# A change to a kernel

A Trainium2 kernel in raw Bass. Each change is traced through the code before it is run; then its result is given, and at the end why.

## The inputs

From the reference program:

~~~python
kernel_name = 'mk_gnn_preln_d4_gnn_r16_7fd9a1'
~~~

The reference program's inputs, by name, type and shape:

~~~text
x: float32 [6250, 256]
src: int32 [100000]
dst: int32 [100000]
edge_type_2: int32 [100000]
L0_gnn_W_in: float32 [256, 256]
L0_gnn_b_in: float32 [256]
L0_gnn_W_agg: float32 [3, 256, 256]
L0_gnn_W_self: float32 [3, 256, 256]
L0_gnn_b_hid: float32 [3, 256]
L0_gnn_W_out: float32 [256, 256]
L0_gnn_b_out: float32 [256]
L1_gnn_W: float32 [256, 256]
L1_gnn_att_src: float32 [8, 32]
L1_gnn_att_dst: float32 [8, 32]
L1_gnn_bias: float32 [256]
L1_gnn_gamma: float32 [256]
L1_gnn_beta: float32 [256]
L2_gnn_W0: float32 [256, 256]
L2_gnn_b0: float32 [256]
L2_gnn_g0: float32 [256]
L2_gnn_beta0: float32 [256]
L2_gnn_W1: float32 [256, 256]
L2_gnn_b1: float32 [256]
L2_gnn_g1: float32 [256]
L2_gnn_beta1: float32 [256]
L3_gnn_W_rel: float32 [2, 256, 256]
L3_gnn_b_rel: float32 [2, 256]
L3_gnn_W_ih: float32 [1024, 256]
L3_gnn_b_ih: float32 [1024]
L3_gnn_b_hh: float32 [1024]
L3_gnn_W1: float32 [128, 256]
L3_gnn_b1: float32 [128]
L3_gnn_W2: float32 [128, 128]
L3_gnn_b2: float32 [128]
L3_gnn_W3: float32 [256, 128]
L3_gnn_b3: float32 [256]
~~~

## The kernel

This version passes the check below. Parts that the changes do not touch are left out, as marked.

~~~python
from contextlib import ExitStack
import concourse.bass as bass
from concourse import mybir
F32 = mybir.dt.float32
F32R = mybir.dt.float32r
I32 = mybir.dt.int32
I16 = mybir.dt.int16
BF16 = mybir.dt.bfloat16
ALU = mybir.AluOpType
ACT = mybir.ActivationFunctionType
AX = mybir.AxisListType.X
P = 128
LN_EPS = 1e-5
SLOPE = 0.2
def build(nc, io, out):
    N, D = io["x"].shape
    E = io["src"].shape[0]
    HEADS, DH = io["L1_gnn_att_src"].shape
    T = -(-N // P)
    NP = T * P
    C = -(-E // P)
    STEPS = C + T - 1
# ... lines 23 to 28 stand in the diff
    K = T // B
    assert K * B == T
    GW = D + HEADS
    NODE = 14
    assert 2 * NP <= 1 << NODE
    LAST = N - (T - 1) * P
    H2 = D // 2
    Q = D // P
    DG = 8
    FOLD = P // DG
    J = NP // FOLD
    assert J * FOLD == NP
    C2 = C // 2
    assert C2 * 2 == C
    PAIR = 2 * P
    BLOCKS = NP // DG
    MEETS = C2 + BLOCKS - 1
    SB2 = -(-MEETS // P)
    ROWS3 = 3 * J
    assert MEETS <= ROWS3 <= SB2 * P
# ... lines 49 to 52 left out
    assert (C2 - 1) // PART <= MORE
    PARTS = BLOCKS + MORE
    AT_ONCE = 8
    KT = PARTS * DG // P
    assert KT * P == PARTS * DG
    GT = 7
    NG = T // GT
    assert NG * GT == T
    COLS = GT * P
    SIZES = [3, 2] * 9 + [3, 3]
    assert sum(SIZES) == KT
    NC = len(SIZES)
    SLABS = 4
    assert NC % SLABS == 0
    FIRST_OF = [sum(SIZES[:c]) for c in range(NC)]
    ctx = ExitStack()
    with ctx:
# ... lines 70 to 97 left out
        SPARE = T
        idx_rel = sb("idx_rel", [P, SB * P], I16)
# ... lines 100 to 102 left out
        READ, WROTE, WRITE, ROWS = range(4)
        TW = 4
        turn_row = sb("turn_row", [1, TURNS * TW], I16)
        step_row = sb("step_row", [1, STEPS], I16)
        left_row = sb("left_row", [1, 4 * T], I16)
        wbuf = sb("wbuf", [P, Q, 1152])
# ... lines 109 to 137 left out
        s_hT = sb("s_hT", [P, Q, P])
        s_u = sb("s_u", [P, 2, Q, P])
        with ExitStack() as scope:
# ... lines 141 to 149 left out
            with ExitStack() as early:
# ... lines 151 to 166 left out
                turn_tmp = sb("turn_tmp", [1, 4, TURNS + T + 1], scope=early)
# ... lines 168 to 200 left out
        with ExitStack() as scope:
            ring = sb("ring", [P, U, GW], scope=scope)
            onehot = sb("onehot", [P, 2 * U, P], scope=scope)
            onehot_t = sb("onehot_t", [P, HALF, P], scope=scope)
            idx_slot = sb("idx_slot", [P, 2 * U], I32, scope=scope)
# ... lines 206 to 214 left out
            hT = sb("hT", [P, B * Q, P], scope=scope)
            tbuf = sb("tbuf", [P, B, GW], scope=scope)
            xb = sb("xb", [P, B, D], scope=scope)
# ... lines 218 to 220 left out
        homes = [ring[:, 0:HALF, :], ring[:, HALF:U, :], tbuf[:, B - HALF:B, :],
# ... lines 222 to 226 left out
        BANK_T, BANK_P = 5, 6
        GB = HALF
# ... lines 229 to 253 left out
        W, R, NLOADS = {}, {}, {}
# ... lines 255 to 264 left out
        W1_AT = 4 * D
        w2 = onehot_t[:, 0, :]
        w3 = hT[:, 2 * Q:3 * Q, :].rearrange("p q c -> p (q c)")
        bias_at = [D + n for n in (0, 4 * Q, 8 * Q, 8 * Q + 1)]
        b_ih, b_hh, b_1, b_2 = (pbuf[:, a:a + n] for a, n in zip(bias_at, (4 * Q, 4 * Q, 1, 1)))
        NLOADS["fi"] += 7
        fi_sums, fi_state, fi_1, fi_2 = hbuf[:, 0, :], hbuf[:, 1, :], hbuf[:, 2, 0:P], hbuf[:, 3, 0:P]
        fi_i, fi_g, fi_o, fi_cell, fi_3 = (xb[:, n, :] for n in range(5))
        b_rel = pbuf[:, 4 * D:4 * D + 2 * Q]
# ... lines 274 to 280 left out
        def params(dma, ph):
            done = sem(ph + "_params")
            ws, rs = LOADS[ph]
            for name, ap in ws:
                n = ap.shape[1]
                dma(wbuf[:, :, W[ph, name]:W[ph, name] + n], ap.rearrange("(q p) n -> p q n", p=P)).then_inc(done, 16)
# ... lines 287 to 291 left out
        BEFORE = ["in", "l0", "l1", "ga", "s0"]
# ... lines 293 to 335 left out
        ONCE = {"dve_made": [("pads_set", 1), ("consts", 1), ("rec2", 1), ("rec_by_dst", 1), ("bound2", 1), ("last_rec2_read", 1), ("bound2_read", 1),
                             ("chunk_i2", 1), ("blocks", 1), ("to_rows", 1), ("rows2_f", 2), ("more_rows", 1), ("bound", 1), ("bound_read", 1),
                             ("chunk_i", 1), ("tile_i", 1), ("edge_f", 2), ("turn_row", 1), ("tables_done", 1), ("deg_out", 1), ("w_att", 2 * Q),
# ... lines 339 to 360 left out
        def by_groups(eng, group):
            with eng.Fori(0, NG // 2) as i:
# ... lines 363 to 369 left out
        GAT, FI = range(2)
        HALVES, FIRST, FINAL = STEPS // HALF, 2, 4
        GAT_TURNS = (HALVES - FIRST - FINAL) // 4
        assert FIRST + 4 * GAT_TURNS + FINAL == HALVES
# ... lines 374 to 385 left out
        for g in ("gat", "fi"):
            for r in range(HOMES):
                loads = 16 * -(-(HALVES - r) // HOMES)
# ... lines 389 to 391 left out
                else:
                    share(g, f"rows{r}", f"gathered_half{r}", loads * HALF)
            if g == "gat":
                for r in range(GT):
                    share("x", f"again{r}", f"stream{r}", 16 * 2)
                share("x", "more_again", "x_rows_more", 32 * 2)
        def by_halves(eng, half, tiles=None):
            def run(n0, count, at):
                got = tiles(n0, count) if tiles else None
                for m in range(count):
                    n = n0 + m
                    half(n, (at + m) % 4, *([got[m]] if tiles else []))
            run(0, FIRST, 0)
            with eng.Fori(0, GAT_TURNS) as i:
                run(i * 4 + FIRST, 4, FIRST)
            run(HALVES - FINAL, FINAL, HALVES - FINAL)
        TAIL = 3
        BY_TURNS = T - TAIL
        LAYERS = ["1", "2", "3"]
# ... lines 411 to 416 stand in the diff
                with eng.Fori(0, BY_TURNS) as m:
                    if regs:
                        eng.load(regs, left_row[0:1, bass.ds(m * 4 + first, len(regs))])
                    slot(m + TURNS, *([eng.snap(r, min_val=0, max_val=BY_TURNS if first else SPARE + n) for n, r in enumerate(regs)] if regs else [None, None]))
            with eng.Else():
                skip()
            for j in range(TAIL):
                slot(TURNS + BY_TURNS + j, BY_TURNS + j, BY_TURNS + j)
        def batches(eng, step):
            with eng.Fori(0, K - 1) as k:
                step(k, True)
            step(K - 1, False)
        BUILD = 24
        assert BUILD % AT_ONCE == 0 and BUILD % 6 == 0 and MEETS % 2 == 0 and (T - 1) * BUILD <= MEETS <= T * BUILD
        def by_meets(eng, turn):
            turn(0, BUILD)
            with eng.Fori(1, T - 1) as t:
                turn(t, BUILD)
            turn(T - 1, MEETS - (T - 1) * BUILD)
        @block.sync
        def _(sp):
            def rows(ap, k):
                return tiled(ap)[:, bass.ds(k * B, B), :]
            def tile_rows(ap, t):
                return tiled(ap)[:, bass.ds(t, 1), :]
# ... lines 442 to 472 left out
            to_regs = [sp.alloc_register(f"sp_to{n}") for n in range(AT_ONCE)]
# ... lines 474 to 476 left out
            def build(t, steps):
                for s in range(steps):
                    if s % AT_ONCE == 0:
                        count = min(AT_ONCE, steps - s)
                        sp.load(to_regs[0:count], to_i[0:1, bass.ds(t * BUILD + s, count)])
                    if s == 10 and not (isinstance(t, int) and t == T - 1):
# ... lines 483 to 490 left out
                    to = sp.snap(to_regs[s % AT_ONCE], min_val=0, max_val=PARTS + AT_ONCE - 1)
                    sp.dma_start(blocks_of[bass.ds(to, 1), :, :].rearrange("o p j -> p o j"),
# ... lines 493 to 503 left out
            def table_after(p, b):
                tiles, ph = (b + 1) * GT, BEFORE[p]
                sp.wait_ge(*ev(ph + "_tab0", 16 + 16 * ((tiles + 1) // 2)))
                sp.wait_ge(*ev(ph + "_tab1", 16 + 16 * (tiles // 2)))
                table_in(p, b)
            def slab_in(p, k, c, i=None):
# ... lines 510 to 512 left out
                cols = bass.ds((k if i is None else i + k) * COLS, COLS)
                sp.dma_start(slab[:, c % SLABS, 0:SIZES[c], :].bitcast(F32),
                             tiled(adj[0:PARTS * DG, :])[:, FIRST_OF[c]:FIRST_OF[c] + SIZES[c], cols]).then_inc(sem(f"slab{c % SLABS}"), 16)
            def dense(p):
# ... lines 517 to 526 left out
                with sp.Fori(0, NG - 2) as i:
# ... lines 528 to 559 left out
            sp.wait_ge(*ev("mm", U + STEPS))
# ... lines 561 to 569 left out
            slot_regs = [sp.alloc_register(f"sp_slot{n}") for n in range(2)]
            out_t = out[0:(T - 1) * P, :].rearrange("(t p) c -> p t c", p=P)
            def result(n, tile, where, at):
                sp.dma_start(rb[:, 0:1, :], tiled(res_end)[:, bass.ds(tile, 1), :]).then_inc(sem(where + "_res"), 16)
                sp.wait_ge(*ev(where + "_res", at))
                sp.sem_inc(sem("slot_res"), 1)
                sp.wait_ge(*ev("fi_y", n + 1))
                if isinstance(tile, int) and tile == T - 1:
                    sp.dma_start(out[(T - 1) * P:N, :], tbuf[0:LAST, 0, 0:D]).then_inc(sem(where + "_out"), 16)
                else:
                    sp.dma_start(out_t[:, bass.ds(tile, 1), :], tbuf[:, 0:1, 0:D]).then_inc(sem(where + "_out"), 16)
                sp.wait_ge(*ev(where + "_out", at))
                sp.sem_inc(sem("slot_out"), 1)
            sp.wait_ge(*ev("x3_all_out", 1))
            with sp.Fori(0, TURNS) as i:
                sp.load(slot_regs[0:1], turn_row[0:1, bass.ds(i * TW + ROWS, 1)])
                result(i, sp.snap(slot_regs[0], min_val=0, max_val=BY_TURNS), "turns", i * 16 + 16)
            def left_result(n, tile, *_):
                if isinstance(n, int):
                    result(n, tile, "turns", 16 * (n - BY_TURNS + 1))
                else:
                    result(n, tile, "left", n * 16 + 16 * (1 - TURNS))
# ... lines 592 to 594 left out
            more_slots(sp, slot_regs[0], left_result, no_results, slot_regs[0:1], 2)
        @block.gpsimd
        def _(pool):
            halves = [pool.alloc_register(f"pool_half{r}") for r in range(HOMES)]
# ... lines 599 to 608 left out
            for n, e in enumerate(sorted(set(sum((TILE_STORES[ph] for ph in AFTER), [])))):
                nc.gpsimd.dma_start(spare[n:n + 1, :], zrows[0:1, :]).then_inc(sem("tile_" + e), 16)
            pool.wait_ge(*ev("chunk_i2", 1))
            for s in range(SB2):
                nc.gpsimd.indirect_dma_start(
                    out=rows2[:, s, :], out_offset=None, in_=recs2,
                    in_offset=bass.IndirectOffsetOnAxis(ap=chunk_i[:, s:s + 1], axis=0)).then_inc(sem("rows2"), 16)
            pool.wait_ge(*ev("chunk_i", 1))
            for s in range(SB):
                nc.gpsimd.indirect_dma_start(
                    out=edge_rows[:, s, :], out_offset=None, in_=recs,
                    in_offset=bass.IndirectOffsetOnAxis(ap=chunk_i1[:, s:s + 1], axis=0)).then_inc(sem("edge_rows"), 16)
            def build(t, steps):
                for s in range(steps):
                    if not isinstance(t, int) or t * BUILD + s >= 4:
                        pool.wait_ge(*ev("degrees", t * BUILD + (s - 3)))
                    nc.gpsimd.tensor_tensor(ends_fold[:, s % 4, :], fold[:], ends_all[:, bass.ds(t * BUILD + s, 1)].broadcast_to([P, FOLD]),
# ... lines 626 to 628 left out
            def tile_rows(ap, t):
                return tiled(ap)[:, bass.ds(t, 1), :]
# ... lines 631 to 636 left out
            def more_rows_in(p):
                for e in range(2):
                    nc.gpsimd.indirect_dma_start(
                        out=X[:, T + e, :].bitcast(F32), out_offset=None, in_=tables[TABLE_OF[p]],
                        in_offset=bass.IndirectOffsetOnAxis(ap=idx_more[:, e:e + 1], axis=0)).then_inc(sem(x_more(p)), 16)
# ... lines 642 to 696 left out
            def gathers(g):
                tab = (gat_table, rel_table)[g]
                def gather(n, r):
                    pool.wait_ge(*ev("idx_ready", n + (HALVES * g + 1)))
                    pool.reg_add(halves[r], halves[r], 1)
                    for u in range(HALF):
                        to = homes[r][:, u, :] if g == GAT else homes[r][:, u, 0:D]
                        nc.gpsimd.indirect_dma_start(
                            out=to, out_offset=None, in_=tab,
                            in_offset=bass.IndirectOffsetOnAxis(ap=idx_slot[:, r * HALF + u:r * HALF + u + 1], axis=0)
# ... lines 707 to 721 left out
            for r in range(2):
                nc.gpsimd.dma_start(b_rel[:, r * Q:(r + 1) * Q], io["L3_gnn_b_rel"][r].rearrange("(q p) -> p q", p=P),
# ... lines 724 to 732 left out
            def messages(k):
                for j in range(GT):
# ... lines 735 to 740 left out
                    nc.gpsimd.dma_start(rel_tiles[:, :, bass.ds(t, 1), :].rearrange("p r o c -> p r (o c)"),
# ... lines 742 to 748 left out
            nc.gpsimd.dma_start(wbuf[:, :, W1_AT:W1_AT + H2], io["L3_gnn_W1"].rearrange("(q p) n -> p q n", p=P)).then_inc(done, 16)
            nc.gpsimd.dma_start(w2, io["L3_gnn_W2"]).then_inc(done, 16)
            nc.gpsimd.dma_start(w3, io["L3_gnn_W3"]).then_inc(done, 16)
            for to, of in ((b_ih, io["L3_gnn_b_ih"]), (b_hh, io["L3_gnn_b_hh"]), (b_1, io["L3_gnn_b1"]), (b_2, io["L3_gnn_b2"])):
# ... lines 753 to 758 left out
            gathers(FI)
            pool.wait_ge(*ev("idx_ready", sum((pool.snap(r) for r in halves[1:]), pool.snap(halves[0]))))
        @block.tensor
        def _(pe):
            regs = [pe.alloc_register(f"pe_tile{u}") for u in range(4 * HALF)]
            def cols(at, n):
                return lambda q: wbuf[:, q, at:at + n]
            def transposed(ps, src):
                for q in range(Q):
                    last = nc.tensor.transpose(ps[:, q * P:(q + 1) * P], src[:, q * P:(q + 1) * P], ident[:])
                return last
            def product(ps, n, w):
                for q in range(Q):
                    last = nc.tensor.matmul(ps[:, 0:n], s_hT[:, q, :], w(q), start=(q == 0), stop=(q == Q - 1))
# ... lines 773 to 789 left out
                def f(t):
                    pe.wait_ge(*ev(ph + "_h", t + 2))
                    pe.wait_ge(*ev(ph + "_own", t + 1))
                    transposed(PS2, src).then_inc(sem(ph + "_T"), 1)
                return f
            def rows_P(ph):
                def f(t):
                    pe.wait_ge(*ev(ph + "_hT", t + 2))
                    pe.wait_ge(*ev(ph + "_lo", t + 1))
                    product(PS1, D, cols(W[ph, "agg"], D)).then_inc(sem(ph + "_P1"), 1)
                    product(PS2, D, cols(W[ph, "self"], D)).then_inc(sem(ph + "_P2"), 1)
# ... lines 801 to 828 left out
            def s1_U(t):
                pe.wait_ge(*ev("s1_hT", t + 2))
                pe.wait_ge(*ev("s1_v0", t + 1))
                for r, ps in enumerate((PS1, PS2)):
                    at = W["s1", f"R{r}"]
                    for b in range(Q):
                        for q in range(Q):
                            last = nc.tensor.matmul(ps[:, b * P:(b + 1) * P], wbuf[:, q, at + b * P:at + (b + 1) * P], s_hT[:, q, :],
                                                    start=(q == 0), stop=(q == Q - 1))
                    last.then_inc(sem(f"s1_P{r + 1}"), 1)
            def s1_V(t):
                for r, ps in enumerate((PS1, PS2)):
                    at = W["s1", f"R{r}"]
                    pe.wait_ge(*ev("s1_u1", t + 2))
                    for q in range(Q):
                        last = nc.tensor.matmul(ps, s_u[:, r, q, :], wbuf[:, q, at:at + D], start=(q == 0), stop=(q == Q - 1))
# ... lines 845 to 848 left out
            def dense(p, k0, i, ph, tile, pace):
                at_row = {}
                if ph:
                    for j in range(GT):
                        for after, stage in STAGES[ph]:
                            at_row.setdefault(min(pace * j + after, KT - 1), []).append((stage, tile(j)[0]))
                for c in range(NC):
                    for u in range(SIZES[c]):
                        d = FIRST_OF[c] + u
                        for stage, t in at_row.get(d, ()):
                            stage(t)
# ... lines 860 to 874 left out
            def passes(p):
# ... lines 876 to 878 left out
                if ph == "l2":
                    pe.wait_ge(*ev("w_att", 2 * Q))
                with pe.Fori(0, NG // 2) as i:
                    dense(p, 1, i, ph, tiles_of(0, i), GT)
                    dense(p, 2, i, ph, tiles_of(1, i), GT)
            def final_tiles(ph):
                for j in range(GT):
                    for after, stage in STAGES[ph]:
                        stage(tiles_of(NG - 1)(j)[0])
# ... lines 888 to 929 left out
            def build(t, steps):
                stages = {8: in_T1, 10: in_P1, 14: in_T2, 16: in_P2}
                for s in range(steps):
                    n, static = t * BUILD + s, isinstance(t, int)
                    if s in stages:
                        stages[s](t)
# ... lines 936 to 944 left out
            def degrees(t, s):
                pe.wait_ge(*ev("ends_fold", t * BUILD + (s + 1)))
                pe.wait_ge(*ev("staged", t * BUILD + (s + 1)))
                static = isinstance(t, int)
# ... lines 949 to 971 left out
            def step_tiles(n, count):
                nc.tensor.load(regs[0:count * HALF], step_row[0:1, bass.ds(n * HALF, count * HALF)])
                return [regs[m * HALF:(m + 1) * HALF] for m in range(count)]
            def logits(n, tiles):
                pe.wait_ge(*ev("oh_t", n + 1))
                if not (isinstance(n, int) and n == 0):
                    pe.wait_ge(*ev("z_less", n))
                for v in range(HALF):
                    last = nc.tensor.matmul(ps_log[:, v, :], onehot_t[:, v, :],
                                            dst_tab[:, bass.ds(nc.tensor.snap(tiles[v], min_val=0, max_val=T - 1), 1), :].rearrange("p t h -> p (t h)"),
                                            start=True, stop=True)
                last.then_inc(sem("log_mm"), 1)
            def gat_half(n, r, tiles):
                ahead = not isinstance(n, int) or n + 2 < HALVES
# ... lines 986 to 992 left out
                if ahead:
                    logits(n + 2, tiles)
            for n in range(2):
                onehots_T(n, n)
                logits(n, step_tiles(n, 1)[0])
            by_halves(pe, gat_half, lambda n, count: step_tiles(n + 2, count) if not isinstance(n, int) or n + 2 + count <= HALVES else
                       step_tiles(n + 2, count - 2) + [None] * 2)
            for bank, (name, items, at) in enumerate((("bs", 1, lambda t, j: acc[:, bass.ds(t, 1), 0:D].rearrange("p t c -> p (t c)")),
                                                      ("bv", B, lambda t, j: hbuf[:, j, :]))):
                def sums(k):
                    for j in range(B):
                        pe.wait_ge(*ev(name + "_rows", k * items + (j + 1 if items > 1 else 1)))
                        first, final = (isinstance(k, int) and k == m and j == n for m, n in ((0, 0), (K - 1, B - 1)))
# ... lines 1006 to 1008 left out
                with pe.Fori(1, K - 1) as k:
# ... lines 1010 to 1015 left out
            def ga_P(k, j):
                pe.wait_ge(*ev("ga_hT", k * B + (FREE + j + 1)))
                pe.wait_ge(*ev("ga_own_next", k * B + (j + 1)))
                for q in range(Q):
                    last = nc.tensor.matmul(psum[:, 4 + j % BANKS, 0:D], hT[:, j * Q + q, :], wbuf[:, q, W["ga", "W0"]:W["ga", "W0"] + D],
                                            start=(q == 0), stop=(q == Q - 1))
                last.then_inc(sem("ga_P"), 1)
            pe.wait_ge(*ev("ga_params", 16 * NLOADS["ga"]))
            with pe.Fori(0, K) as k:
# ... lines 1025 to 1032 left out
            def slot_T(n):
                pe.wait_ge(*ev("fi_sums", n + 1))
                pe.wait_ge(*ev("slot_hT", n + 1))
                pe.wait_ge(*ev("slot_taken", 2 * n + 1 if isinstance(n, int) else n * 2 + 1))
                transposed(psum[:, BANK_T, :], fi_sums).then_inc(sem("slot_T"), 1)
            def gates_P(bank, gates, b, unit):
                def f(n, *_):
                    if b == 0:
                        pe.wait_ge(*ev("slot_hT", n + 2))
                        pe.wait_ge(*ev("slot_taken", n * 2 + 1))
                    at = gates[b // Q] * D + b % Q * P
                    for q in range(Q):
                        last = nc.tensor.matmul(psum[:, bank, b * P:(b + 1) * P], wbuf[:, q, at:at + P], hT[:, q, :],
                                                start=(q == 0), stop=(q == Q - 1))
                    if b == len(gates) * Q - 1:
                        last.then_inc(sem("slot_P"), 1)
                return f
            def layer_P(unit, pairs, cols_n):
                def f(n, *_):
                    if unit == "1":
                        pe.wait_ge(*ev("fi_state", n + 1))
                    pe.wait_ge(*ev("layer_taken", layer_count(n, unit)))
                    for q, (a, b) in enumerate(pairs):
# ... lines 1056 to 1069 stand in the diff
                        pe.wait_ge(*ev("onehot", i * U + (ONEHOTS[FI] + u + 1)))
                        pe.wait_ge(*ev("summed", i * U + (STEPS + u + 1)))
# ... lines 1072 to 1085 stand in the diff
                    for n, name in enumerate(["slot_T"] + ["slot_P"] * 2 + ["layer_P"] * len(LAYERS)):
# ... lines 1087 to 1100 stand in the diff
                def f(t):
                    act.wait_ge(*ev(f"{ph}_{name}", t + 2))
                    act.wait_ge(*ev(f"{ph}_{hT_free[0]}", t + hT_free[1]))
                    nc.scalar.copy(s_hT[:, :, :].rearrange("p q c -> p (q c)"), ps).then_inc(sem(f"{ph}_h{name}"), 1)
                return f
            def high(ph, ps, stored, parity, place):
                act.wait_ge(*ev(f"{ph}_tab{parity}", place * 16 + 16))
                nc.scalar.copy(s_tab[:, parity, 0:D], ps).then_inc(sem(ph + "_hi"), 1)
            for a, to in enumerate((edge_col, edge_key)):
                for h in range(2):
                    act.wait_ge(*ev("rows2_T", 2 * a + h + 1))
                    for f in range(0, SB2, 4):
                        n = min(4, SB2 - f)
                        last = nc.scalar.copy(to[:, h, f * P:(f + n) * P], psT[:, f:f + n, :].rearrange("p f c -> p (f c)"))
                    last.then_inc(sem("rows2_T_read"), 1)
            for a, to in enumerate((keep_all, ends_all)):
                act.wait_ge(*ev("all_rows", a + 1))
                last = nc.scalar.copy(to[:].rearrange("p (b j) -> p b j", b=3), psum[:, 0:3, 0:J])
                last.then_inc(sem("all_rows_read"), 1)
            for a, to in enumerate((idx_rel, node_loc)):
# ... lines 1121 to 1135 left out
            def key_squares(t, m):
                for s in range(2 * m, 2 * m + 2):
                    for h in range(2):
                        last = nc.scalar.activation(key_sq[:, m % 3, s % 2, h, :], iota_row[:], ACT.Square,
                                                    bias=edge_key[:, h, bass.ds(t * BUILD + s, 1)], scale=-1.0)
                last.then_inc(sem("key_sq"), 1)
            def build(t, steps):
                stages = {2: in_sd, 4: in_h, 5: taken_T("in", "T1", PS2_IN, ("P3", 1)), 8: taken_T("in", "T2", PS2_IN, ("P1", 2)), 9: in_hi}
                for m in range(steps // 2):
                    n, static = t * (BUILD // 2) + m, isinstance(t, int)
                    if m in stages:
                        stages[m](t)
# ... lines 1148 to 1197 left out
            def put_indices(n, r, g, idx):
                static = isinstance(n, int) and n < 4
                act.wait_ge(*ev("mm", U + STEPS * g if static else n * HALF + (U + STEPS * g - 3 * HALF)))
                nc.scalar.copy(idx_slot[:, r * HALF:(r + 1) * HALF], idx[:, bass.ds(n * HALF, HALF)]).then_inc(sem("idx_ready"), 1)
# ... lines 1202 to 1210 left out
            def gat_half(n, r):
                for ahead, f in ((3, lambda: put_indices(n + 3, (r + 3) % 4, GAT, idx_by_dst)), (2, lambda: take_onehots(n + 2)),
                                 (1, lambda: weights(n + 1, (r + 1) % 4))):
                    if not isinstance(n, int) or n + ahead < HALVES:
# ... lines 1215 to 1223 left out
            def squares(k):
                act.wait_ge(*ev("bv_dev", k + 1))
                for j in range(B):
                    if not isinstance(k, int):
# ... lines 1228 to 1230 left out
            with act.Fori(1, K) as k:
# ... lines 1232 to 1239 left out
            with act.Fori(0, K) as k:
# ... lines 1241 to 1246 left out
                for j in range(B):
                    act.wait_ge(*ev("ga_T", k * B + (j + 1)))
                    nc.scalar.copy(hT[:, j * Q:(j + 1) * Q, :].rearrange("p q c -> p (q c)"), psum[:, j % BANKS, 0:Q * P]).then_inc(sem("ga_hT"), 1)
# ... lines 1250 to 1279 left out
            def s1(tile, k0, i):
# ... lines 1281 to 1285 left out
                for j in range(GT):
# ... lines 1287 to 1291 left out
                    for r, ps in enumerate((PS1, PS2)):
                        act.wait_ge(*ev("s1_P2", t + 2))
                        act.wait_ge(*ev("s1_P4", t + 1))
                        for q in range(Q):
                            last = nc.scalar.activation(s_u[:, r, q, :], ps[:, q * P:(q + 1) * P], ACT.Relu, bias=b_rel[:, r * Q + q:r * Q + q + 1])
# ... lines 1297 to 1308 left out
            left = act.alloc_register("act_left")
            columns = iter(range(64))
            def slot_take_T(n, *_):
                act.wait_ge(*ev("slot_T", n + 1))
                nc.scalar.copy(hT[:, 0:Q, :].rearrange("p q c -> p (q c)"), psum[:, BANK_T, 0:Q * P]).then_inc(sem("slot_hT"), 1)
            def fi_tanh(n, *_):
                act.wait_ge(*ev("fi_cell", n + 1))
                nc.scalar.activation(fi_cell, fi_cell, ACT.Tanh).then_inc(sem("fi_tanh"), 1)
            def gates(unit, bank, kinds):
                def f(n, *_):
                    act.wait_ge(*ev("slot_P", n * 2 + (1 if unit == "ig" else 2)))
                    for b, (gate, func, to) in enumerate(kinds):
                        for m in range(Q):
                            last = nc.scalar.activation(to[:, m * P:(m + 1) * P], psum[:, bank, (b * Q + m) * P:(b * Q + m + 1) * P], func,
                                                        bias=b_ih[:, gate * Q + m:gate * Q + m + 1])
                    last.then_inc(sem("slot_taken"), 1)
                return f
            def layer(unit, to, b):
                def f(n, *_):
# ... lines 1328 to 1342 stand in the diff
                with act.Fori(1, TURNS // 2 - 1) as i:
                    turn(i * 2, 0)
# ... lines 1345 to 1373 stand in the diff
            once_n = [0]
            def once(ins):
                once_n[0] += 1
                then(ins, "dve_once", once_n[0])
            def shifted(to, of, bits, op=ALU.logical_shift_left):
                once(V.tensor_scalar(to, of, bits, None, op0=op))
            def copied(to, of):
                return V.tensor_scalar(to, of, 1.0, None, op0=ALU.mult)
            V.memset(zeros[:], 0.0)
            V.memset(edges[:, 0:2, :], NP - 1)
            V.memset(edges[:, 2, :], 0)
            V.memset(zrows, 0.0).then_inc(sem("pads_set"), 1)
            starts = iter(range(64, 192))
            for names, value in (([f"tile_{e}" for e in sorted(set(sum(TILE_EVENTS.values(), [])))], 1),
                                 (("sp_tab0", "sp_own_out0"), 16),
                                 (("slot_hT", "slot_taken", "slot_out", "layer_taken"), 1)):
                for e in names:
                    at = next(starts)
                    V.memset(carrier[:, at:at + 1], 0.0).then_inc(sem(e), value)
            V.memset(turn_row[:], 0)
            V.memset(block_row[:], 0.0)
            V.memset(ones[:], 1.0).then_inc(sem("mm"), U)
            V.memset(carrier[:, 5:6], 0.0).then_inc(sem("summed"), GB)
# ... lines 1397 to 1513 left out
            n = TURNS + BY_TURNS
# ... lines 1515 to 1517 left out
            once(V.tensor_scalar(come_t[:, 0:TURNS], tile_row[:, 0:STEPS].rearrange("p (t u) -> p t u", u=U)[:, :, 0],
                                 float(BY_TURNS), None, op0=ALU.min))
            once(V.tensor_tensor_scan(done_t[:, 1:n + 1], all_ones[0:1, 0:n], come_t, 0.0, op0=ALU.add, op1=ALU.min))
            same, read = tiles_same[:, 0:n], tiles_read[:, 0:n]
            once(V.tensor_tensor(same, done_t[:, 0:n], done_t[:, 1:n + 1], ALU.is_equal))
            once(V.tensor_scalar(read, done_t[:, 0:n], -1.0, float(SPARE), op0=ALU.mult, op1=ALU.add))
            once(V.tensor_tensor(read, read, same, ALU.mult))
            once(V.tensor_tensor(read, read, done_t[:, 0:n], ALU.add))
            once(V.tensor_tensor(same, same, read, ALU.add))
            left_of = left_row[0:1, 0:4 * BY_TURNS].rearrange("p (m e) -> p m e", e=4)
            turns_of = turn_row[0:1, :].rearrange("p (t e) -> p t e", e=TW)
            for e, (at, tiles) in enumerate(((READ, read), (WRITE, same), (ROWS, done_t[:, 0:n]))):
                once(V.tensor_copy(turns_of[:, :, at], tiles[:, 0:TURNS]))
                once(V.tensor_copy(left_of[:, :, e], tiles[:, TURNS:n]))
            once(V.tensor_copy(turns_of[:, 1:TURNS, WROTE], same[:, 0:TURNS - 1]))
            then(V.tensor_copy(left_row[0:1, 4 * T - 1:4 * T], done_t[:, TURNS:TURNS + 1]), "turn_row")
            dve.wait_ge(*ev("edge_T_read", 2))
            once(V.tensor_scalar(idx_by_dst[:], idx_rel[:], float(NP), float(-NP), op0=ALU.is_ge, op1=ALU.mult))
            once(V.tensor_tensor(idx_by_dst[:], idx_by_dst[:], idx_rel[:], ALU.add))
# ... lines 1537 to 1571 left out
            def hot_columns(t, s):
                n, static = t * BUILD + s, isinstance(t, int)
                if not static or n >= 4:
                    dve.wait_ge(*ev("meet_mm", t * BUILD + (s - 3)))
                for h in range(2):
                    V.tensor_scalar(hot_j[:, s % 4, h, :], iota_j[:], edge_col[:, h, bass.ds(n, 1)], None, op0=ALU.is_equal).then_inc(sem("hot_j"), 1)
            def build(t, steps):
                stages = {0: in_stats, 1: in_moments, 2: in_variance, 6: in_scale, 7: in_shift, 12: in_h0, 20: in_rows}
                for s in range(steps):
                    n, static = t * BUILD + s, isinstance(t, int)
                    if s in stages:
                        stages[s](t)
# ... lines 1584 to 1590 left out
                    V.scalar_tensor_tensor(out=staged[:, s % AT_ONCE, :], in0=staged[:, (s - 1) % AT_ONCE, :].bitcast(F32),
                                           scalar=keep_all[:, bass.ds(n, 1)], in1=psum[:, s % 4, 0:J],
# ... lines 1593 to 1610 left out
            def mean_and_own(p, tile, k0, i, j):
# ... lines 1612 to 1616 left out
                V.scalar_tensor_tensor(out=g_x[:, j, :], in0=g_x[:, j, :], scalar=rdeg[:, bass.ds(t, 1)],
# ... lines 1618 to 1645 left out
            for a, name in enumerate(("att_src", "att_dst")):
                for q in range(Q):
                    once(V.tensor_tensor(s_xn[:], wbuf[:, q, wg:wg + D], row("l2", name), ALU.mult))
                    then(V.tensor_reduce(wbuf[:, q, wg + D + a * HEADS:wg + D + (a + 1) * HEADS], heads(s_xn[:]),
                                         axis=AX, op=ALU.add), "w_att", a * Q + q + 1)
            def l2(tile, k0, i):
                sums(2, tile, k0, i)
                mean_and_own(2, tile, k0, i, 0)
                for j in range(GT):
# ... lines 1655 to 1668 left out
                    at = bass.ds(t, 1)
# ... lines 1670 to 1684 left out
            def make_onehots(step, u):
                V.tensor_tensor(onehot[:, u:u + HALF, :], iota_row[:].unsqueeze(1).broadcast_to([P, HALF, P]),
                                node_loc[:, bass.ds(step, HALF)].unsqueeze(2).broadcast_to([P, HALF, P]),
                                ALU.is_equal).then_inc(sem("onehot"), HALF)
            def add_sums(step, g, bank, tile, w, wait=True):
                if wait:
                    dve.wait_ge(*ev("mm", step + (U + STEPS * g + 1)))
                dve.wait_ge(*ev("summed", step + (GB + STEPS * g)))
                a = acc[:, bass.ds(V.snap(tile, min_val=0, max_val=T - 1), 1), 0:w].rearrange("p t c -> p (t c)")
                V.tensor_tensor(a, a, psum[:, bank, 0:w], ALU.add).then_inc(sem("summed"), 1)
            def step_tiles(n, count):
                V.load(regs[0:count * HALF], step_row[0:1, bass.ds(n * HALF, count * HALF)])
                return [regs[m * HALF:(m + 1) * HALF] for m in range(count)]
            def gat_logits(n, r):
                if not isinstance(n, int) or n > 0:
# ... lines 1700 to 1706 left out
            def gat_half(n, r, tiles):
                first = isinstance(n, int) and n == 0
                dve.wait_ge(*ev("edge_w", n + 1))
                if not first:
                    dve.wait_ge(*ev("mm", n * HALF + U))
                for v in range(HALF):
                    if not first:
                        add_sums((n - 1) * HALF + v, GAT, v, tiles[v], GW, wait=False)
                    V.tensor_tensor(heads(homes[r][:, v, 0:D]), heads(homes[r][:, v, 0:D]),
                                    homes[r][:, v, D:GW].unsqueeze(2).broadcast_to([P, HEADS, DH]), ALU.mult).then_inc(sem("msg"), 1)
                if not isinstance(n, int) or n + 1 < HALVES:
                    gat_logits(n + 1, (r + 1) % 4)
                if not isinstance(n, int) or n + 3 < HALVES:
# ... lines 1720 to 1724 left out
            def last_tiles(n, count):
                if isinstance(n, int) and n == 0:
                    return [None] + step_tiles(0, count - 1)
                return step_tiles(n - 1, count)
            by_halves(dve, gat_half, last_tiles)
            for v, tile in enumerate(step_tiles(HALVES - 1, 1)[0]):
                add_sums((HALVES - 1) * HALF + v, GAT, v, tile, GW)
            dve.wait_ge(*ev("summed", GB + STEPS))
# ... lines 1733 to 1742 left out
            with dve.Fori(0, K) as k:
                t = bass.ds(k * B, B)
# ... lines 1745 to 1754 left out
            def deviations(k):
                t = bass.ds(k * B, B)
                if not isinstance(k, int):
# ... lines 1758 to 1760 left out
            with dve.Fori(1, K) as k:
# ... lines 1762 to 1769 left out
            def ga_x2(k, j):
                n = k * B + (j + 1)
                then(V.tensor_tensor(xb[:, j, :], acc[:, bass.ds(k * B + j, 1), 0:D].rearrange("p t c -> p (t c)"), bn_a[:], ALU.mult),
# ... lines 1773 to 1851 left out
            by_groups(dve, s1)
            dve.wait_ge(*ev("fi_params", 16 * NLOADS["fi"]))
            V.tensor_tensor(b_ih, b_ih, b_hh, ALU.add).then_inc(sem("fi_bias"), 1)
            summed_at = [None]
            columns = iter(range(16, 64))
            def fi_take_sums(n, r, w):
                dve.wait_ge(*ev("summed", summed_at[0]))
                copied(fi_sums, acc[:, bass.ds(r, 1), 0:D].rearrange("p t c -> p (t c)")).then_inc(sem("fi_sums"), 1)
            def fi_cells(n, r, w):
                dve.wait_ge(*ev("slot_taken", n * 2 + 2))
                V.tensor_tensor(fi_cell, fi_i, fi_g, ALU.mult).then_inc(sem("fi_cell"), 1)
            def fi_states(n, r, w):
                dve.wait_ge(*ev("fi_tanh", n + 1))
                dve.wait_ge(*ev("slot_taken", n * 2 + 3))
                V.tensor_tensor(fi_state, fi_o, fi_cell, ALU.mult).then_inc(sem("fi_state"), 1)
            def fi_result(n, r, w):
                dve.wait_ge(*ev("layer_P", layer_count(n, "3")))
                dve.wait_ge(*ev("slot_out", n + 1))
                V.tensor_tensor(fi_3, psum[:, BANK_LAYERS, 0:D], row("fi", "b3"), ALU.add).then_inc(sem("layer_taken"), 1)
# ... lines 1871 to 1908 stand in the diff
    import numpy as _np
    import concourse.bacc as _bacc
    from concourse import mybir as _mybir
    from concourse.bass_utils import run_bass_kernel_spmd as _run
    nc = _bacc.Bacc("TRN2", target_bir_lowering=False, num_devices=1)
    arrays, io = {}, {}
    for name, value in inputs.items():
        a = _np.asarray(value)
        if name in _TRANSPOSED:
            a = a.swapaxes(-1, -2)
        a = _np.ascontiguousarray(a)
        arrays["in_" + name] = a
        io[name] = nc.dram_tensor("in_" + name, a.shape, _mybir.dt.from_np(a.dtype), kind="ExternalInput").ap()
    out = nc.dram_tensor("out_x", inputs["x"].shape, _mybir.dt.float32, kind="ExternalOutput").ap()
    build(nc, io, out)
    return _run(nc, [arrays], core_ids=[0]).results[0]["out_x"]
~~~

## The check

Each version is built for the chip and then run in the instruction-level simulator with its race detector on. The run must end, and the outputs must be finite and agree with the reference within bounds. A version can fail by a data race, a semaphore race, a deadlock, NaN or inf, wrong values, a read of memory that it has not written, or a refusal by the build. The simulator fills memory that was never written with NaN and refuses most reads of bytes that still belong to an earlier tile. The race detector takes semaphore waits and drains, with what follows from them, as order. Queue order serves between TensorE's matmuls and transposes, except in the row-tile case below; on another engine it does not order a compute instruction's write after an earlier compute instruction's read, whatever the distance. It also counts as data races, when nothing orders them, two engines on one PSUM bank and 32-partition quadrant, reads included; two matmuls from different row tiles of one tiling mode into one bank and quadrant; and two Pool instructions in which different Q7 cores both read or both write the same 16 partitions, the cores being counted from each operand's start partition. A wait on an engine's compute instruction covers its earlier compute instructions. Most reads of SBUF or PSUM bytes last written under another tensor's name are refused, padding included.

## Change 1, to the kernel above

~~~diff
--- before.py
+++ after.py
@@ -23,6 +23,7 @@
     U = 10
     HALF = U // 2
     TURNS = STEPS // U
+    assert TURNS % 2 == 1
     assert TURNS * U == STEPS
     SB = -(-(STEPS + HALF) // P)
     B = 7
@@ -411,6 +412,17 @@
         BANK_LAYERS = 7
         def layer_count(n, unit):
             return n * len(LAYERS) + (LAYERS.index(unit) + 1)
+        def at_unit(stages, i, u):
+            for at, stage in stages:
+                behind, unit = divmod(at, U)
+                n = i - behind if behind else i
+                if unit == u and not (isinstance(n, int) and not 0 <= n < TURNS):
+                    yield n, stage
+        def after_turns(stages, *args):
+            for i in range(TURNS, TURNS + 3):
+                for u in range(U):
+                    for n, stage in at_unit([s for s in stages if s[0] // U], i, u):
+                        stage(n, *args)
         def more_slots(eng, reg, slot, skip, regs=None, first=0):
             eng.load([reg], left_row[0:1, 4 * T - 1:4 * T])
             with eng.If(eng.snap(reg) < BY_TURNS):
@@ -1056,14 +1068,12 @@
                         last = nc.tensor.matmul(psum[:, BANK_LAYERS, 0:cols_n], a, b, start=(q == 0), stop=(q == len(pairs) - 1))
                     last.then_inc(sem("layer_P"), 1)
                 return f
-            def edge_pass(front, back):
+            def edge_pass(stages):
                 pe.wait_ge(*ev("fi_params", 16 * NLOADS["fi"]))
-                def turn(i, lag, r0):
+                def turn(i, r0):
                     for u in range(U):
-                        if u in front:
-                            front[u](i)
-                        if lag > 0 and u in back:
-                            back[u](i - 1)
+                        for n, stage in at_unit(stages, i, u):
+                            stage(n)
                         r, v = r0 + u // HALF, u % HALF
                         if r < 2 or v == 0:
                             pe.wait_ge(*ev(home(FI, r, v), landed(i * 2 + u // HALF, r)))
@@ -1072,14 +1082,13 @@
                         nc.tensor.matmul(psum[:, u % GB, 0:D], onehot[:, u, :], homes[r][:, v, 0:D],
                                          start=True, stop=True).then_inc(sem("mm"), 1)
                 for i in range(2):
-                    turn(i, i, 2 * i)
+                    turn(i, 2 * i)
                 with pe.Fori(1, TURNS // 2) as i:
-                    turn(i * 2, 1, 0)
-                    turn(i * 2 + 1, 1, 2)
+                    turn(i * 2, 0)
+                    turn(i * 2 + 1, 2)
                 for i in range(TURNS // 2 * 2, TURNS):
-                    turn(i, 1, i % 2 * 2)
-                for u in sorted(back):
-                    back[u](TURNS - 1)
+                    turn(i, i % 2 * 2)
+                after_turns(stages)
                 def skip():
                     pe.wait_ge(*ev("layer_taken", 1 + layer_count(TURNS - 1, LAYERS[-1])))
                     pe.wait_ge(*ev("slot_taken", 1 + 2 * TURNS))
@@ -1087,14 +1096,13 @@
                         nc.tensor.matmul(psum[:, 7, 511 - n:512 - n], ident[:], ident[:, 0:1], start=True,
                                          stop=True).then_inc(sem(name), BY_TURNS)
                 def all_of(n, *tiles):
-                    for stage in (front, back):
-                        for u in sorted(stage):
-                            stage[u](n)
+                    for at, stage in stages:
+                        stage(n)
                 more_slots(pe, regs[0], all_of, skip)
-            edge_pass({1: slot_T} | {3 + b: gates_P(BANK_P, (0, 2), b, "ig") for b in range(2 * Q)}
-                      | {3 + 2 * Q + b: gates_P(BANK_T, (3,), b, "o") for b in range(Q)},
-                      {4: layer_P("1", [(wbuf[:, q, W1_AT:W1_AT + H2], fi_state[:, q * P:(q + 1) * P]) for q in range(Q)], P),
-                       6: layer_P("2", [(w2, fi_1)], P), 8: layer_P("3", [(fi_2, w3)], D)})
+            edge_pass([(4, slot_T)] + [(6 + b, gates_P(BANK_P, (0, 2), b, "ig")) for b in range(2 * Q)]
+                      + [(U + b, gates_P(BANK_T, (3,), b, "o")) for b in range(Q)]
+                      + [(U + 5, layer_P("1", [(wbuf[:, q, W1_AT:W1_AT + H2], fi_state[:, q * P:(q + 1) * P]) for q in range(Q)], P)),
+                         (U + 8, layer_P("2", [(w2, fi_1)], P)), (2 * U + 2, layer_P("3", [(fi_2, w3)], D))])
         @block.scalar
         def _(act):
             def taken_T(ph, name, ps, hT_free):
@@ -1328,15 +1336,15 @@
                     act.wait_ge(*ev("layer_P", layer_count(n, unit)))
                     nc.scalar.activation(to, psum[:, BANK_LAYERS, 0:P], ACT.Relu, bias=b).then_inc(sem("layer_taken"), 1)
                 return f
-            def edge_pass(idx, slot, counts):
+            def edge_pass(idx, stages, counts):
                 for n in range(4):
                     put_indices(n, n, FI, idx)
                 def turn(i, at):
-                    for h in range(2):
-                        for behind, f in slot[h]:
-                            if not isinstance(i, int) or i >= behind:
-                                f(i - behind)
-                        if not isinstance(i, int) or 2 * i + 4 + h < HALVES:
+                    for u in range(U):
+                        for n, stage in at_unit(stages, i, u):
+                            stage(n)
+                        h = u // HALF
+                        if u % HALF == HALF - 1 and (not isinstance(i, int) or 2 * i + 4 + h < HALVES):
                             put_indices(i * 2 + (4 + h), at + h, FI, idx)
                 for i in range(2):
                     turn(i, i % 2 * 2)
@@ -1345,29 +1353,25 @@
                     turn(i * 2 + 1, 2)
                 for i in range(TURNS // 2 * 2 - 2, TURNS):
                     turn(i, i % 2 * 2)
-                for behind, f in slot[0] + slot[1]:
-                    if behind:
-                        f(TURNS - behind)
+                after_turns(stages)
                 def skip():
                     act.wait_ge(*ev("layer_taken", 1 + layer_count(TURNS - 1, LAYERS[-1])))
                     for name, times in counts:
                         at = next(columns)
                         nc.scalar.copy(act_carrier[:, at:at + 1], part[:]).then_inc(sem(name), BY_TURNS * times)
                 def all_of(n, *tiles):
-                    for now in range(2):
-                        for behind, f in slot[0] + slot[1]:
-                            if behind == now:
-                                f(n)
+                    for at, stage in stages:
+                        stage(n)
                 more_slots(act, left, all_of, skip)
-            edge_pass(idx_rel, ([(1, fi_tanh), (0, slot_take_T)],
-                                [(1, layer("1", fi_1, b_1)), (0, gates("ig", BANK_P, ((0, ACT.Sigmoid, fi_i), (2, ACT.Tanh, fi_g)))),
-                                 (1, layer("2", fi_2, b_2)), (0, gates("o", BANK_T, ((3, ACT.Sigmoid, fi_o),)))]),
+            edge_pass(idx_rel, [(HALF, slot_take_T), (U, gates("ig", BANK_P, ((0, ACT.Sigmoid, fi_i), (2, ACT.Tanh, fi_g)))),
+                                (U + 1, gates("o", BANK_T, ((3, ACT.Sigmoid, fi_o),))), (U + 2, fi_tanh),
+                                (U + HALF + 1, layer("1", fi_1, b_1)), (U + HALF + 3, layer("2", fi_2, b_2))],
                       (("fi_tanh", 1), ("slot_hT", 1), ("slot_taken", 2), ("layer_taken", 2)))
         @block.vector
         def _(dve):
             V = nc.vector
             regs = [dve.alloc_register(f"dve_tile{u}") for u in range(4 * HALF)]
-            slot_regs = [dve.alloc_register(f"dve_slot{n}") for n in range(2)]
+            slot_regs = [dve.alloc_register(f"dve_slot{n}") for n in range(TW + 1)]
             def then(ins, name, value=1):
                 ins.then_inc(sem(name), 1)
                 dve.wait_ge(*ev(name, value))
@@ -1871,38 +1875,38 @@
                 dve.wait_ge(*ev("layer_taken", 1 + layer_count(n, "3")))
                 dve.wait_ge(*ev("slot_res", n + 1))
                 V.tensor_tensor(tbuf[:, 0, 0:D], fi_3, rb[:, 0, :], ALU.add).then_inc(sem("fi_y"), 1)
-            def edge_pass(front, back, counts):
+            def edge_pass(stages, counts):
                 make_onehots(0, 0)
                 dve.wait_ge(*ev("acc_zero", 2))
-                def turn(i, last):
-                    tiles = step_tiles(i * 2, 2)
-                    V.load(slot_regs, turn_row[0:1, bass.ds(i * TW + READ, 2)])
+                def turns(i, count):
+                    tiles = step_tiles(i * 2, 2 * count)
+                    V.load(slot_regs[0:(count - 1) * TW + 1], turn_row[0:1, bass.ds(i * TW + READ, (count - 1) * TW + 1)])
+                    for m in range(count):
+                        turn(i + m, tiles[2 * m] + tiles[2 * m + 1], slot_regs[m * TW])
+                def turn(i, tiles, read):
                     for u in range(U):
-                        if u in front:
+                        for n, stage in at_unit(stages, i, u):
                             summed_at[0] = i * U + (GB + STEPS * FI + u)
-                            front[u](i, V.snap(slot_regs[0], min_val=0, max_val=SPARE), None)
-                        if last and u in back:
-                            back[u](i - 1, None, None)
+                            stage(n, V.snap(read, min_val=0, max_val=SPARE), None)
                         if u % HALF == 0:
                             make_onehots(i * U + (u + HALF), (u + HALF) % U)
-                        add_sums(i * U + u, FI, u % GB, (tiles[0] + tiles[1])[u], D)
-                turn(0, False)
-                with dve.Fori(1, TURNS) as i:
-                    turn(i, True)
+                        add_sums(i * U + u, FI, u % GB, tiles[u], D)
+                turns(0, 1)
+                turns(1, 2)
+                with dve.Fori(1, TURNS // 2) as i:
+                    turns(i * 2 + 1, 2)
                 dve.wait_ge(*ev("summed", GB + STEPS * GATHERS))
                 summed_at[0] = GB + STEPS * GATHERS
-                for u in sorted(back):
-                    back[u](TURNS - 1, None, None)
+                after_turns(stages, None, None)
                 def skip():
                     for name, times in counts:
                         at = next(columns)
                         V.memset(carrier[:, at:at + 1], 0.0).then_inc(sem(name), BY_TURNS * times)
                 def all_of(n, *tiles):
-                    for stage in (front, back):
-                        for u in sorted(stage):
-                            stage[u](n, *tiles)
+                    for at, stage in stages:
+                        stage(n, *tiles)
                 more_slots(V, regs[0], all_of, skip, regs[1:3])
-            edge_pass({0: fi_take_sums}, {0: fi_cells, 2: fi_states, 9: fi_result},
+            edge_pass([(0, fi_take_sums), (U + 1, fi_cells), (U + 4, fi_states), (2 * U + 4, fi_result)],
                       tuple((name, 1) for name in ("fi_sums", "fi_cell", "fi_state", "fi_y", "layer_taken")))
 _TRANSPOSED = ("L2_gnn_W0", "L2_gnn_W1", "L3_gnn_W_rel", "L3_gnn_W_ih", "L3_gnn_W1", "L3_gnn_W2", "L3_gnn_W3")
 def kernel(**inputs):
~~~

### Trace

1. The hunks, in order.
- `assert TURNS % 2 == 1` is new.
- `at_unit` and `after_turns` are new. They place a stage at position `at`: `at // U` turns behind, at unit `at % U`.
- PE `edge_pass` takes one list. `slot_T` moves from 1 to 4, ig gates from 3.. to 6.., o gates to U+b, layers to 15, 18 and 22. It touches banks 5, 6, 7, `hT`, `fi_state`, `fi_1`, `fi_2`, and semaphores `slot_T`, `slot_P`, `layer_P`.
- ACT gets a list: take 5, ig 10, o 11, tanh 12, layer 1 at 16, layer 2 at 18. `put_indices` goes at units 4 and 9.
- DVE `slot_regs` grows to TW+1 = 5. `edge_pass` handles two turns per loop trip, with one load of 20 tile registers and one of 5 slot registers. Stages are sums 0, cells 11, states 14, result 24.

2. Sizes. `wbuf` is 1152 wide, W1_AT = 4D and H2 = D/2, so D = 256 and Q = 2 fit exactly: 1024 + 128. The ig gates take b = 0..3 at 6..9, 512 fp32 columns, one bank. The o gates take 10 and 11. Does the new assert hold? `FIRST + 4 * GAT_TURNS + FINAL == HALVES` gives HALVES = 6 + 4g, and HALVES = 2·TURNS, so TURNS = 3 + 2g, odd. It holds.

3. Coverage of turns.
- DVE: `turns(0,1)` does turn 0 and `turns(1,2)` does 1 and 2. `Fori(1, TURNS//2)` does 2i+1 and 2i+2: first trip 3 and 4, last trip TURNS-2 and TURNS-1. All once.
- PE: 0, 1, then 2i and 2i+1 from 2, then the odd last turn. With i symbolic the smallest turn is 2, so `n = i - behind` with behind = 2 is 0, never negative. Static turns 0 and 1 are filtered by `0 <= n < TURNS`.
- DVE symbolic turns start at 3, so n is at least 1. ACT's largest behind is 1 and its symbolic turns start at 2.

4. Flush. `after_turns` on PE at i = TURNS gives o(T-1) at u0 and u1, L3(T-2) at u2, L1(T-1) at u5, L2(T-1) at u8. At TURNS+1 it gives L3(T-1). Here T-1 means the last turn. DVE: cells, states, result(T-2), then result(T-1). ACT: ig, o, tanh, layers. Each stage runs exactly TURNS times before `more_slots`, so counts there start at n = TURNS as before. List order in `all_of` follows the dataflow on all three engines.

5. Register loads. `step_tiles(i * 2, 2 * count)` with count 2 loads 4·HALF = 20 registers, the length of `regs`. `tiles[2*m] + tiles[2*m+1]` gives ten tiles for turn i+m. The slot load reads `turn_row` from i·4, 5 elements; READ is 0, so turn i+1's entry is register 4 = `slot_regs[m * TW]`. The last load begins at 4(TURNS-2) and ends at 4·TURNS-3, inside TURNS·4. `V.memset(turn_row[:], 0)` and the column copies wrote it. The bytes and index agree.

6. Could the new positions deadlock? Write each need with its producer's position, in units for slot n.
- PE slot_T 4 needs sums 0, ACT o(n-1) at 1.
- ACT take 5 needs 4. PE ig 6 needs 5. ACT ig 10 needs 9.
- PE o 10 needs 5; ACT o 11 needs PE 11, which needs nothing later.
- DVE cells 11 needs 10; tanh 12 needs 11; states 14 needs 12 and 11.
- PE L1 15 needs 14, and `layer_taken` 3n+1 from result(n-1), which is 24-10 = 14.
- ACT 16 needs 15; PE L2 18 needs 16; ACT 18 needs PE 18; PE L3 22 needs 18; result 24 needs 22.
`put_indices` at unit 4 waits for mm of step 10i+4 exactly, and at unit 9 for 10i+9; both lie at ACT's own position. A gather's indices come four halves ahead. PE mm(s) needs add(s-5), and add(s) needs mm(s). Every need points backwards, so no cycle forms.

7. Is single-buffered `hT` overwritten early? ACT take(n) waits `slot_T` n+1. PE issues o(n-1) at 10n and 10n+1, slot_T(n) at 10n+4, and the Trainium skill's TensorE page states that matmuls complete in program order. The reads of o(n-1) are over. Closed.

8. Banks. BANK_T: slot_T(n) waits `slot_taken` 2n+1, ACT's o(n-1) read; o(n) waits `slot_hT` n+2, ACT's read of the transpose. BANK_P: ig(n) waits `slot_taken` 2n+1. Bank 7: L1, L2, L3 wait 3n+1, 3n+2, 3n+3, each reached only after the previous reader. These waits meet the PSUM page's bank × quadrant rule. Edge sums use banks 0..4.

9. `fi_i`, `fi_g`: does ig(n) on ACT overwrite what cells(n-1) reads? ACT ran tanh(n-1) at 10n+2, waiting `fi_cell` n, before ig(n) at 10n+10. `fi_o`: o(n) at 10n+11 follows ACT layer1(n-1) at 10n+6, whose `layer_P` wait implies PE waited `fi_state` n, the end of states(n-1). Both are ordered.

10. `fi_cell` has a DVE write after a DVE read, which queue order does not cover. cells(n) waits `slot_taken` 2n+2, from ACT ig(n), itself after layer1(n-1) at 10n+6, which implies states(n-1) is complete. `fi_state`: states(n) waits `slot_taken` 2n+3, after ACT saw L1(n-1) complete. `fi_sums`: take(n) waits `summed` through step 10n-1, whose add waited for its mm, issued after slot_T(n-1) at 10n-6. All three chains reach the earlier read.

11. `fi_1`: layer1(n) waits L1(n), issued after L2(n-1). `fi_2`: layer2(n) waits L2(n) at 10n+18, after L3(n-1) at 10n+12. `fi_3` and `tbuf[:, 0]`: result(n) waits `slot_out` n+1, and the sync engine increments that after waiting `fi_y` n. Result order is kept, so the final store of a tile still comes last.

12. Values: sums stay at unit 0 with `summed_at` = 10i + GB + STEPS, so the tile read has the same sums. `layer_taken` has increments from ACT and DVE, but step 8 makes them strictly alternate, so no wait is met by a different one. The initial memset increments are untouched. The skip branch still follows all flushed stages.

13. Weighing. No fault is found. The riskiest access is ACT's o(n) write of `fi_o` against states(n-1), closed through layer1(n-1) and `pe.wait_ge(*ev("fi_state", n + 1))`. Some risk remains in register pressure on DVE from three more registers, whose limit the Trainium skill does not say. The forecast is a pass.

Verdict before the run: it passes the check (chance of passing: 85 in 100).

### Result

The version passed the check. It also gave the right result on a Trainium2 chip.

## Why change 1 passed

A near version failed with a data race:

~~~text
RaceCondition: Single-core race (core 0)
READ(xb) without proper synchronization with prior op WRITE(xb) which is DVE instruction #9609, but this READ is only synchronized with DVE instructions through #9606.
Prior Instruction I-24724 : DVE TensorTensor wait:S[slot_out]>=R[DVE_tmp_24600] out=[dt.float32@xb_set+1024:[[1792, 128], [1, 256]]] in=[dt.float32@psum_set+3584:[[4096, 128], [1, 256]], dt.float32@pbuf_set:[[1536, 128], [1, 256]]] op=AluOpType.add  update:S[layer_taken]++1
[cut]
~~~

From that version to this one:

~~~diff
--- before.py
+++ after.py
@@ -1893,5 +1893,6 @@
                         add_sums(i * U + u, FI, u % GB, tiles[u], D)
                 turns(0, 1)
-                with dve.Fori(0, TURNS // 2) as i:
+                turns(1, 2)
+                with dve.Fori(1, TURNS // 2) as i:
                     turns(i * 2 + 1, 2)
                 dve.wait_ge(*ev("summed", GB + STEPS * GATHERS))
~~~

The change most easily breaks where a stage lags two turns, because `at_unit` drops `not 0 <= n < TURNS` only when `n` is a Python int. A loop variable passes the filter unchecked. `fi_result` sits at `2 * U + 4`. `turns(1, 2)` keeps turn 1 static, so its n = -1 is dropped. `dve.Fori(1, TURNS // 2)` then starts at turn 3, where n is 1.

The near version had `dve.Fori(0, TURNS // 2)`, so its first trip ran turn 1 symbolically and issued `fi_result` with n = -1. Its waits become `layer_P` 0, `slot_out` 0, `layer_taken` 1 and `slot_res` 0. The opening memset has already given `layer_taken` its 1, so `dve.wait_ge(*ev("layer_taken", 1 + layer_count(n, "3")))` passes without the write of `fi_3`.

The message fits. DVE #9609 waits on `slot_out`, adds `psum_set+3584` and `pbuf`, writes `xb_set+1024` (4 × 256, so `fi_3`) and increments `layer_taken`. The unnamed reader, ordered only through #9606, is likely the next add into `tbuf[:, 0, 0:D]`. The code gives the filter and the counts. The message shows that DVE queue order does not cover this read after write. The near version's extra `fi_y` increment would also disturb the output order (not run).

The trace in hindsight. The forecast was right. Step 3 decided it: it set symbolic DVE turns from 3 and "n is at least 1", which is exactly what the near version lost, though it did not name the already met `layer_taken` wait as the consequence. Step 12 is false in "strictly alternate": per slot ACT increments `layer_taken` twice, in layers 1 and 2, and DVE once, in `fi_result`. The order is fixed, so its finding that no wait is met by a wrong increment still holds. The other positions, lags, register counts and semaphore values recount correctly. The result settles the doubt in step 13 about DVE registers: growth from 2 to 5 slot registers built and ran, on the chip as well.

To carry over. When stages are scheduled several turns behind and a filter drops out-of-range turns only for static indices, check that each engine's first symbolic turn is at least its largest lag; otherwise a stage with a negative index may find its waits already met by initial semaphore counts.
